# A change to a kernel

A Trainium2 kernel in Tile. Each change is traced through the code before it is run; then its result is given, and at the end why.

## The reference

~~~python
import numpy as np
import jax
import jax.numpy as jnp
def _softmax(x, axis=-1):
    return jax.nn.softmax(x, axis=axis)
def _gelu(x):
    return jax.nn.gelu(x, approximate=True)
def _silu(x):
    return jax.nn.silu(x)
def _sigmoid(x):
    return jax.nn.sigmoid(x)
def _layernorm(x, axis=-1, eps=1e-5):
    m = jnp.mean(x, axis=axis, keepdims=True)
    v = jnp.var(x, axis=axis, keepdims=True)
    return (x - m) / jnp.sqrt(v + eps)
def _scatter_add(tgt, idx, src, axis=0):
    return tgt.at[idx].add(src)
def _segment_sum(src, seg, n):
    return jax.ops.segment_sum(src, seg, n)
kernel_name = 'mk_gnn_preln_d1_gnn_64_194223'
def setup_inputs(seed: int = 0):
    np.random.seed(seed)
    _w = jnp.asarray
    def _rec_inputs():
        import jax
        import jax.numpy as jnp
        _gk = jax.random.key(seed)
        x = -0.000202 + 1 * jax.random.normal(jax.random.fold_in(_gk, 1), (100000, 64), jnp.float32)
        _s = jax.random.randint(jax.random.fold_in(_gk, 2), (1600000,), 0, 100000, jnp.int32)
        _d = jax.random.randint(jax.random.fold_in(_gk, 3), (1600000,), 0, 100000, jnp.int32)
        _loop = jnp.arange(100000, dtype=jnp.int32)
        src = jnp.concatenate([_s, _d, _loop])
        dst = jnp.concatenate([_d, _s, _loop])
        _o = jnp.argsort(dst, stable=True)
        src = src[_o]
        dst = dst[_o]
        return x, src, dst
    x, src, dst = _rec_inputs()
    def _L0_gnn_setup():
        import jax, jax.numpy as jnp
        import numpy as np
        V = 100000
        E = 1600000
        C_IN = 64
        C_OUT = 64
        key = jax.random.key(seed)
        k1, k2, k3, k4, k5 = jax.random.split(key, 5)
        features = jax.random.normal(k1, (V, C_IN), dtype=jnp.float32)
        src = jax.random.randint(k2, (E,), 0, V, dtype=jnp.int32)
        tgt = jnp.sort(jax.random.randint(k3, (E,), 0, V, dtype=jnp.int32))
        W = jax.random.normal(k4, (C_OUT, 2 * C_IN), dtype=jnp.float32) * (1.0 / np.sqrt(2 * C_IN))
        b = jax.random.normal(k5, (C_OUT,), dtype=jnp.float32) * 0.01
        return {'features': features, 'src': src, 'tgt': tgt, 'W': W, 'b': b}
    _L0_gnn_all = _L0_gnn_setup()
    _L0_gnn_in = {k: v for k, v in _L0_gnn_all.items() if k in ('W', 'b', )}
    del _L0_gnn_all
    return {
        "x": x,
        "src": src,
        "dst": dst,
        "L0_gnn_W": _L0_gnn_in["W"],
        "L0_gnn_b": _L0_gnn_in["b"],
    }
def reference(x, src, dst, L0_gnn_W, L0_gnn_b):
    import jax
    import jax.numpy as jnp
    def _L0_gnn_ref(features, src, tgt, W, b):
        import jax, jax.numpy as jnp
        import numpy as np
        V = 100000
        E = 1600000
        C_IN = 64
        C_OUT = 64
        num_v = features.shape[0]
        local = features[tgt]
        nbr = features[src]
        x = jnp.concatenate([local, nbr - local], axis=-1)
        y = jnp.einsum('ec,oc->eo', x, W) + b
        s = jax.ops.segment_sum(y, tgt, num_segments=num_v)
        cnt = jax.ops.segment_sum(jnp.ones((y.shape[0],), y.dtype), tgt, num_segments=num_v)
        cnt = cnt[:, None]
        return jnp.where(cnt > 0, s / jnp.maximum(cnt, 1.0), 0.0)
    h = jnp.maximum(_layernorm(x, axis=-1), 0.0)
    x = x + _L0_gnn_ref(h, src, dst, L0_gnn_W, L0_gnn_b)
    return x
~~~

## The kernel

This version passes the check below. Parts that the changes do not touch are left out, as marked.

~~~python
from contextlib import ExitStack, contextmanager, nullcontext
import numpy as np
import concourse.bacc as bacc
import concourse.bass as bass
import concourse.tile as tile
from concourse import mybir
from concourse._compat import with_exitstack
from concourse.bass import ds
from concourse.bass_utils import run_bass_kernel_spmd
from concourse.masks import make_identity
F32 = mybir.dt.float32
BF16 = mybir.dt.bfloat16
I32 = mybir.dt.int32
I16 = mybir.dt.int16
AF = mybir.ActivationFunctionType
ALU = mybir.AluOpType
AX = mybir.AxisListType
PSUM = bass.MemoryType.PSUM
DRAM = bass.MemoryType.DRAM
POOL = mybir.EngineType.Pool
SP = mybir.EngineType.SP
DVE = mybir.EngineType.DVE
PE = mybir.EngineType.PE
ACT = mybir.EngineType.Activation
P = 128
P = 128
EPS = 1e-5
J = 28
CHUNK = P * J
QUADS = 32, 32
LANES = len(QUADS)
KG = 4
JH = 7
LAG = 3
GATHER = 1150
FILL = 0.055
REST = 4
GAP = 5
DUE = 18
HELD = 3
HOTS = 3
KEPT = 3
JA = 16
W = 4
G = P // W
CH = 256
NT = CH // P
CS = 640
NB = CS // P
NR = 3
REACH = NR * P
SHIFT = CS - REACH
KS = 32
KW = 2 * KS
NO = CH // KS
NX = 2
SLOTS = NX * KS
SPILL = 48
JOIN = 4
BITS = 8
FETCH = 320
PAD = 64
D = 4
BIAS = 0x30000000
END = 0x3A000000
PIECES = 1024, 1024
HEAD = 10
AHEAD = 200
COUNTS = 1
GAIN = 2.0 ** 40
PART = 256
TG = 4
SEG = 32
CUTS = 0, 16, 48, 80, 104, 128
SL = 8
SUB = 8
GP = 4
def f32_of(bits):
    return float(np.array([bits], np.uint32).view(np.float32)[0])
def rows_of(v):
    return -(-(v + 2 * P) // (P * SUB)) * P * SUB
def nodes_per_step(npt):
    return max(t for t in range(4, 29, 4) if npt % t == 0)
def plan(v, e):
    wl = 1 << int(np.log2(33 * CH * 1.05))
    ew = wl - PAD
    nw = sum(QUADS) * W
    return wl, nw, -(-(e - nw * ew) // CHUNK)
@with_exitstack
def gnn_preln(ctx: ExitStack, tc, x, src_w, dst_w, src_p, dst_p, src_a, dst_a, wT, b, out, V, E):
    nc = tc.nc
    R, C = x.shape
    C1 = C + 1
    C3 = 3 * C
    CE = C3 + 1
    CT = C3 + 2
    NPT = R // P
    T = nodes_per_step(NPT)
    NL, _, EW = src_w.shape
    WL = EW + PAD
    BASES = [sum(QUADS[:l]) for l in range(NL)]
    SETS = sum(QUADS)
    NCB = -(-V // CS)
    NE = NCB + 1
    NG = -(-NCB // SL)
    FROM = [*CUTS, NE]
    LEAD = FROM[1]
    NSG = len(FROM) - 1
    KEEP = SEG // TG
    NTB = -(-NCB // TG)
    RT = max(R, NCB * CS)
    NCH = src_p.shape[0]
    NMT = -(-NCH // P)
    NF = src_a.shape[0]
    ASIDE = V + P
    assert NT == 2 and NB == 5 and W * KS == P and 2 * CE + NT <= 512
    assert 2 * C == P and SL % GP == 0 and NCB % GP and max(QUADS) <= G
    assert NCB % JOIN == 1 and SL % JOIN == 0 and SEG % TG == 0
    assert NE - FROM[-2] > 4 * GP and NSG > 1 and NTB - FROM[-2] // TG >= SEG // TG
    assert all(a % SL == 0 and 4 * GP <= z - a <= SEG for a, z in zip(FROM, FROM[1:]))
    consts = ctx.enter_context(tc.tile_pool(name="consts", bufs=1))
    dram = ctx.enter_context(tc.tile_pool(name="dram", bufs=1, space=DRAM))
    hb = dram.tile([R, C], F32, name="hb")
    h3 = dram.tile([RT, CT], BF16, name="h3")
    acc = dram.tile([R, C1], F32, name="acc")
    NBR = -(-(SETS * W + NCH) // P)
    shared = dram.tile([NBR * P, C1], F32, name="shared")
    shared_i = dram.tile([NBR * P, 1], I32, name="shared_i")
    base_f = dram.tile([NMT, P], F32, name="base_f")
    base_i = dram.tile([2, NMT, P], I32, name="base_i")
    wb_d = dram.tile([2, SETS * W, 1], I32, name="wb_d")
    LONG = P * WL + NT * P
    ksort = dram.tile([NL * LONG, 1], I32, name="ksort")
    sr_d = dram.tile([SETS, NCB, 2, P], I16, name="sr_d")
    dt_d = dram.tile([NG, P, SETS, SL * 2 * D], I16, name="dt_d")
    et_d = dram.tile([P, SETS, (NO + NX) * D], I16, name="et_d")
    xs_d = dram.tile([P, SETS, NX], I32, name="xs_d")
    part_d = dram.tile([SETS, P, W, NT * CE], F32, name="part_d")
    tables = dram.tile([NTB, P, TG, NB * CT], BF16, name="tables")
    ident = consts.tile([P, P], F32, name="ident")
    make_identity(nc, ident)
    identb = consts.tile([P, P], BF16, name="identb")
    nc.vector.tensor_copy(identb, ident)
    iota = consts.tile([P, P], F32, name="iota")
    nc.gpsimd.iota(iota, pattern=[[1, P]], base=0, channel_multiplier=0,
                   allow_small_or_imprecise_dtypes=True)
    eps = consts.tile([P, 1], F32, name="eps")
    nc.vector.memset(eps, EPS)
    w_mean = consts.tile([P, 2, C], F32, name="w_mean")
    w_own = consts.tile([P, 2, C], F32, name="w_own")
    nc.vector.memset(w_mean, 0.0)
    nc.vector.memset(w_own, 0.0)
    for i in range(2):
        nc.sync.dma_start(w_own[i * C:i * C + C, i], wT[:C])
        nc.sync.dma_start(w_mean[i * C:i * C + C, i], wT[C:])
    nc.vector.tensor_sub(w_own, w_own, w_mean)
    base_b = consts.tile([P, NMT * P], F32, name="base_b")
    base_r = consts.tile([1, NMT * P], I32, name="base_r")
    pcols = consts.tile([P, NR], F32, name="pcols")
    nc.gpsimd.iota(pcols, pattern=[[P, NR]], base=0, channel_multiplier=1,
                   allow_small_or_imprecise_dtypes=True)
    pcol = pcols[:, 0:1]
    inner = consts.tile([P, 1], F32, name="inner")
    nc.vector.tensor_scalar(inner, pcol, float(P - 1), None, op0=ALU.is_lt)
    wb_r = consts.tile([1, SETS * W], I32, name="wb_r")
    turns = consts.tile([1, 2], I32, name="turns")
    ones = consts.tile([P, 1], F32, name="ones")
    nc.vector.memset(ones, 1.0)
    onesb = consts.tile([P, 1], BF16, name="onesb")
    nc.vector.memset(onesb, 1.0)
    odd = consts.tile([P, 2 + 5 * LANES], F32, name="odd")
    nc.vector.memset(odd, 0.0)
    b_sb = consts.tile([P, C], F32, name="b_sb")
    nc.sync.dma_start(b_sb, b.to_broadcast([P, C]))
    b3 = consts.tile([3 * 32, 2, C], BF16, name="b3")
    nc.vector.memset(b3, 0.0)
    b_part = consts.tile([P, C], BF16, name="b_part")
    for i in range(3):
        nc.vector.tensor_copy(b_part, b_sb)
        nc.vector.tensor_sub(b_sb, b_sb, b_part)
        nc.vector.tensor_copy(b3[32 * i:32 * i + 1], b_part[32 * i:32 * i + 1, None, :].to_broadcast([1, 2, C]))
    ones3 = consts.tile([3 * 32, P], BF16, name="ones3")
    nc.vector.memset(ones3, 1.0)
    x_v = x.rearrange("(p t) c -> p t c", p=P)
    hb_v = hb.rearrange("(p t) c -> p t c", p=P)
    h3_v = h3[:R].rearrange("(p t) c -> p t c", p=P)
    acc_v = acc.rearrange("(p t) c -> p t c", p=P)
    out_v = out.rearrange("(p t) c -> p t c", p=P)
    turns_ps = ctx.enter_context(tc.tile_pool(name="turns_ps", bufs=1, space=PSUM))
    t32 = turns_ps.tile([P, (P + CH) // 2], I32, name="t32")
    turned = {P: t32.bitcast(I16)[:, :P], CH: t32.bitcast(I16)[:, P:]}
    with tc.tile_pool(name="once", bufs=1) as once:
        t16 = once.tile([P, P + CH], I16, name="t16")
# ... lines 194 to 198 left out
    lane_keys = [firsts.enter_context(tc.tile_pool(name="keys0", bufs=1, side="right")).tile([P, WL], F32, name="keys0")]
    def load_keys(l):
        nc.sync.dma_start(lane_keys[l].bitcast(I32)[:, :EW], dst_w[l])
    with tc.tile_pool(name="pre", bufs=2) as pre, tc.tile_pool(name="small", bufs=4) as small, \
            tc.tile_pool(name="pre_ps", bufs=1, space=PSUM) as pre_ps, \
            tc.tile_pool(name="st_ps", bufs=2, space=PSUM) as st_ps:
        xts = {}
        def load_x(t):
            if t < NPT:
                xts[t] = pre.tile([P, T, C], F32, name="xt", bufs=5)
                nc.sync.dma_start(xts[t], x_v[:, t:t + T])
        load_x(0)
        load_x(T)
        zeros = pre.tile([P, T, C1], F32, name="zeros", bufs=1)
# ... lines 213 to 217 left out
        least = small.tile([P, NMT], F32, name="least", bufs=1)
        most = small.tile([P, NMT], F32, name="most", bufs=1)
        nc.vector.memset(least, 0.0)
        nc.vector.memset(most, 0.0)
        def bounds(m):
            n = min(P, NCH - m * P)
            d = pre.tile([P, CHUNK], I32, name="d")
# ... lines 225 to 231 left out
            span = small.tile([P, NMT], F32, name="span", bufs=1)
# ... lines 233 to 235 left out
            l_ps = pre_ps.tile([NMT, 2, P], F32, name="l_ps")
            nc.tensor.transpose(l_ps[:, 0], least, ident)
            nc.tensor.transpose(l_ps[:, 1], most, ident)
            l_f = small.tile([NMT, P], F32, name="l_f", bufs=1)
            nc.vector.tensor_copy(l_f, l_ps[:, 0])
            l_i = small.tile([NMT, 2, P], I32, name="l_i", bufs=1)
# ... lines 242 to 248 left out
        def center(t):
            if t >= NPT:
                return
            load_x(t + 2 * T)
            xt = xts.pop(t)
            st = st_ps.tile([P, 5, T], F32, name="st", bufs=3)
            nc.vector.tensor_reduce(st[:, 0], xt, axis=AX.X, op=ALU.add)
            nc.vector.tensor_scalar_mul(st[:, 1], st[:, 0], 1.0 / C)
            nc.vector.tensor_sub(xt, xt, st[:, 1, :, None].to_broadcast([P, T, C]))
            sq = pre.tile([P, T, C], F32, name="sq", bufs=4)
            nc.scalar.activation(sq, xt, AF.Square)
            begun[t] = xt, st, sq
        center(0)
        for t in range(0, NPT, T):
# ... lines 263 to 268 left out
            parts = pre.tile([P, T, CT], BF16, name="parts", bufs=3)
# ... lines 270 to 281 left out
    with tc.tile_pool(name="few", bufs=1) as few, ExitStack() as early:
        rows = early.enter_context(tc.tile_pool(name="rows", bufs=3))
        index = early.enter_context(tc.tile_pool(name="index", bufs=2))
# ... lines 285 to 287 left out
        def pinned(to):
            traced = nc.cur_bb.bb.instructions
            end = traced[-1]
            yield
            assert nc.cur_bb.bb.instructions is traced
            k = len(traced)
            while traced[k - 1] is not end:
                k -= 1
            for i in traced[k:]:
                if i.engine == to.engine:
                    tc.add_manual_dep(i, to.name, mybir.DependencyInfo(mybir.DependencyClass.NoSync,
                                                                       mybir.DependencyReason.DATA), reason="pinned")
        def after(engine):
            return pinned(last[engine].ins) if engine in last else nullcontext()
        def number(at, engine, most):
            with after(engine):
                return nc.values_load(at, engines=[engine], min_val=0, max_val=most)
        def behind():
            return after(DVE)
        EDGE = P - KS
        def parted(edge, of):
            nc.vector.tensor_copy(edge[EDGE:], of[EDGE:])
            nc.vector.tensor_scalar(of[EDGE:], of[EDGE:], inner[EDGE:], None, op0=ALU.mult)
        def store(base, at, edge, part, n):
            assert cleared
            with after(SP):
                row = nc.values_load(base, engines=[SP], min_val=0, max_val=V)
                last[SP] = nc.sync.dma_start(shared[at], edge)
                nc.sync.dma_start(acc[ds(row + 1, n)].rearrange("(b p) c -> p b c", p=P), part)
# ... lines 317 to 319 left out
        def add_later(due, add):
            later.append((count[0] + due, add))
            later.sort(key=lambda of: of[0])
        def add_now(all_of_them=False):
            while later and cleared and (all_of_them or (later[0][0] <= count[0] and count[0] - count[1] >= GAP)):
                later.pop(0)[1]()
                count[1] = count[0]
        def one_hot(out, numbers, n):
            shape = [out.shape[0], out.shape[1], n // D, D]
            return nc.vector.tensor_tensor(out.rearrange("p k (a d) -> p k a d", d=D),
                                    numbers[:, :, None].to_broadcast(shape),
                                    turned[n].rearrange("p (a d) -> p a d", d=D)[:, None].to_broadcast(shape),
                                    ALU.is_equal)
        def chunks(n):
            def numbers(q):
                k = min(KG, n - q)
                at = slice(q, q + k)
                si = index.tile([P, KG, J], I32, name="si")
                di = index.tile([P, KG, J], I32, name="di", bufs=1)
# ... lines 339 to 342 left out
                rel = index.tile([P, KG, J], F32, name="rel", bufs=1)
                nc.vector.tensor_sub(rel[:, :k], di[:, :k], base_b[:, at][:, :, None].to_broadcast([P, k, J]))
                near = index.tile([P, KG, J, D], I16, name="near")
# ... lines 346 to 348 left out
            def addition(q, sums, edge):
                store(base_r[0:1, q:q + 1], slice(SETS * W + q, SETS * W + q + 1), edge[P - 1:], sums[:, None], P)
# ... lines 351 to 353 left out
            for k in range(n * parts + 1):
                q, part = divmod(k, parts)
                u = q % KG
                if q < n:
                    if u == 0 and part == 0:
                        si, near = ahead
                    hot = rows.tile([P, JH, P], BF16, name="hot", bufs=HOTS)
                    nb = rows.tile([P, JH, CT], BF16, name="nb", bufs=HOTS)
                    with behind():
                        one_hot(hot, near[:, u, part * JH:part * JH + JH], P)
                for j in range(JH):
# ... lines 365 to 370 left out
                    if before is not None and j == HELD:
                        ps = room["ps"].tile([P, 512], F32, name="gp")
                        with after(PE):
                            for i in range(JH):
                                last[PE] = nc.tensor.matmul(ps[:, :CE], lhsT=before[0][:, i], rhs=before[1][:, i, :CE],
                                                            start=i == 0, stop=i == JH - 1)
                        if before[2] == 0:
                            raw = rows.tile([P, parts, CE], F32, name="raw", bufs=2)
                        nc.scalar.copy(raw[:, before[2]], ps[:, :CE])
                        if before[2] == parts - 1:
                            done = before[3], raw
                    if done is not None and (j == HELD - 1 or j == JH - 1 and q == n):
                        sums = rows.tile([P, C1], F32, name="sums", bufs=LAG + 2)
                        edge = rows.tile([P, C1], F32, name="edge", bufs=LAG + 2)
# ... lines 385 to 392 left out
                    if q < n:
                        add_now()
                        yield True
                if u == KG - 2 and part == parts - 1 and q + 2 < n:
                    with behind():
                        ahead = numbers(q + 2)
                if q < n:
                    before = (hot, nb, part, q)
        def drain(events):
            for _ in events:
                pass
        def sort_lane(l, keys, piece, few, ps):
            PIECE = PIECES[l]
            whole = keys.bitcast(I32)
            wb = piece.tile([P, 4], F32, name="wb")
# ... lines 408 to 413 left out
            wb_i = piece.tile([P, 2], I32, name="wb_i")
            nc.vector.tensor_copy(wb_i, wb[:, 0:2])
            mine = slice(BASES[l] * W, (BASES[l] + QUADS[l]) * W)
            for x in range(2):
                for i in range(W):
                    nc.sync.dma_start(wb_d[x, mine].rearrange("(g i) o -> i g o", i=W)[i],
                                      wb_i[i * G:i * G + QUADS[l], x:x + 1])
            nc.sync.dma_start(wb_r[:, mine], wb_d[0, mine].rearrange("w o -> o w"))
            nc.sync.dma_start(shared_i[mine], wb_d[0, mine])
            scratch = piece.tile([P, 6, PART], I32, name="scratch", bufs=1)
# ... lines 424 to 439 left out
            def compare():
                if held:
                    lo, hi, tmp, _ = held.pop()
                    nc.vector.tensor_tensor(lo, tmp, hi, ALU.min)
                    last[DVE] = nc.vector.tensor_tensor(hi, tmp, hi, ALU.max)
            def exchange(lo, hi, tmp, *of):
                if held and any(a < y and x < z for a, z in of for x, y in held[0][3]):
                    compare()
                last[ACT] = nc.scalar.copy(tmp, lo)
                compare()
                held.append((lo, hi, tmp, of))
            def merge(p, k):
                def blocks(b, q, m):
                    r = keys[:, 2 * p * b:2 * p * (b + q)].rearrange("p (b l) -> p b l", l=2 * p)
                    if k < p:
                        r = r[:, :, k:2 * p - k]
                    r = r.rearrange("p b (m s t) -> p b m s t", s=2, t=k)
                    tmp = ps.tile([P, PIECE], F32, name="tmp")
                    exchange(r[:, :, :, 0], r[:, :, :, 1],
                             tmp[:, :q * m * k].rearrange("p (b m t) -> p b m t", b=q, t=k),
                             (2 * p * b, 2 * p * (b + q)))
                def run(a, n):
                    tmp = ps.tile([P, PIECE], F32, name="tmp")
                    exchange(keys[:, a:a + n], keys[:, a + k:a + k + n], tmp[:, :n],
                             (a, a + n), (a + k, a + k + n))
                def groups(a, n):
                    r = keys[:, a:a + 2 * k * n].rearrange("p (m s t) -> p m s t", s=2, t=k)
                    tmp = ps.tile([P, PIECE], F32, name="tmp")
                    exchange(r[:, :, 0], r[:, :, 1], tmp[:, :n * k].rearrange("p (m t) -> p m t", t=k),
                             (a, a + 2 * k * n))
# ... lines 470 to 500 left out
            pos = piece.tile([P, NCB + 2], F32, name="pos", bufs=1)
            nc.vector.memset(pos[:, 0:1], 0.0)
            nc.vector.memset(pos[:, NCB + 1:], float(EW))
            junk = piece.tile([P, 2, wide], BF16, name="junk", bufs=1)
            bound_i = piece.tile([P, NCB + 1], I32, name="bound_i", bufs=1)
            nc.gpsimd.iota(bound_i, pattern=[[CS, NCB + 1]], base=0, channel_multiplier=0)
            nc.vector.tensor_scalar(bound_i, bound_i, 10, BIAS, op0=ALU.logical_shift_left, op1=ALU.bitwise_or)
            bound = piece.tile([P, NCB + 1], F32, name="bound", bufs=1)
            nc.vector.tensor_scalar_mul(bound, bound_i.bitcast(F32), GAIN)
            nth = 0
            def around(c):
                r = next(r for a, z, r in spans if a <= c < z)
                a = min(max(c // 2 * two + c % 2 * (two // 2) - r, 0), WL - 2 * r)
                return slice(a, a + 2 * r)
            def count_next():
                nonlocal nth
                nth += 1
                at = around(nth)
                nc.scalar.activation(junk[:, 0, :at.stop - at.start], keys[:, at], AF.Sign, bias=bound[:, nth:nth + 1],
                                     scale=-GAIN, accum_out=pos[:, nth:nth + 1])
# ... lines 521 to 536 left out
            for t in range(len(tail) + 2 * regions):
                for i in range(regions):
                    q = t - 2 * i
                    if 0 <= q < len(tail):
                        if i < len(tail[q]):
                            part, n = tail[q][i]
                            part()
                            due = min(due + n * COUNTS / PIECE, 4.0)
                            while due >= 1.0 and nth < NCB and around(nth + 1).stop <= ready:
                                count_next()
                                due -= 1.0
                            yield 2.083 * n + 290
                        if q == len(tail) - 1:
# ... lines 550 to 552 left out
                            if a < WL:
                                nc.sync.dma_start(
                                    ksort[l * LONG:l * LONG + P * WL].rearrange("(w l) o -> w (l o)", w=P)[:, a:ready],
                                    keys[:, a:ready].bitcast(I32))
            assert ready == WL and not held
            end = piece.tile([NT, P], F32, name="end", bufs=1)
            nc.vector.memset(end, f32_of(END))
# ... lines 560 to 589 left out
            sizes = piece.tile([P, NCB + 1], F32, name="sizes", bufs=1)
            nc.vector.tensor_sub(sizes, pos[:, 1:], pos[:, :NCB + 1])
            nc.vector.tensor_scalar(flags[:, 3:4], sizes[:, NCB:], float(CH), None, op0=ALU.is_gt)
            size = few.tile([P, NCB], F32, name="size", bufs=LANES)
            nc.vector.tensor_copy(size, sizes[:, :NCB])
            row = few.tile([P, 1], F32, name="row", bufs=LANES)
            nc.gpsimd.iota(row, pattern=[[0, 1]], base=l * LONG, channel_multiplier=WL,
                           allow_small_or_imprecise_dtypes=True)
            at_i = few.tile([P, NCB + NO // 2], I32, name="at_i", bufs=LANES)
# ... lines 599 to 604 left out
        def fill_lane(l, piece, took):
            at_i, row, size = slots[l]
            flags = odd[:, 1 + 5 * l:6 + 5 * l]
            ng = QUADS[l]
            mine = slice(BASES[l], BASES[l] + ng)
            lost = piece.tile([P, NCB], F32, name="lost", bufs=1)
            high = piece.tile([P, NCB], F32, name="high", bufs=1)
            first = piece.tile([P, NCB], I32, name="first", bufs=1)
            nc.gpsimd.iota(first, pattern=[[CS, NCB]], base=BIAS >> 10, channel_multiplier=0)
            off = piece.tile([P, NG * SL], I32, name="off", bufs=1)
# ... lines 615 to 620 left out
            def apart_keys(k, kf):
                m = min(SL, NCB - k * SL)
                n = m // JOIN
                bits = piece.tile([P, BITS, SL], I32, name="bits", bufs=1)
# ... lines 625 to 627 left out
                moved = piece.tile([P, SL // JOIN, JOIN - 1, FETCH], I32, name="moved", bufs=1)
# ... lines 629 to 642 left out
                keys = piece.tile([P, SL, KW], I32, name="keys", bufs=1)
# ... lines 644 to 650 left out
            def fetch(k):
                fetched[k] = kf = piece.tile([P, SL // JOIN, FETCH], I32, name="kf", bufs=2)
                starts = range(k * SL, min(k * SL + SL, NCB), JOIN) if k < NG else [NCB]
                for h, c in enumerate(starts):
                    last[POOL] = nc.gpsimd.indirect_dma_start(
                        out=kf[:, h, :NO * KS if k == NG else FETCH if c + JOIN <= NCB else KW], out_offset=None, in_=ksort,
                        in_offset=bass.IndirectOffsetOnAxis(ap=at_i[:, c:c + 1], axis=0))
                    took()
                    yield
            def spread(numbers, n, to):
                t16 = piece.tile([P, 2 * SL * KS], I16, name="t16", bufs=2)
                nc.vector.transpose(t16[:, :n * KS], numbers)
                t4 = piece.tile([P, G, 2 * SL, D], I16, name="t4", bufs=1)
                nc.scalar.copy(t4[:, :, :n], t16[:, :n * KS].rearrange("p (c g) -> p g c", g=G)[:, :, :, None]
                               .to_broadcast([P, G, n, D]))
                nc.sync.dma_start(to.rearrange("p g (c d) -> p g c d", d=D), t4[:, :ng, :n])
            yield from fetch(0)
            for k in range(NG):
# ... lines 669 to 673 left out
                sr = piece.tile([P, SL, KW], I32, name="sr", bufs=1)[:, :m]
                nc.vector.tensor_scalar(sr, kf, 10, None, op0=ALU.logical_shift_right)
                nc.vector.tensor_tensor(sr, sr, first[:, c0:c0 + m, None].to_broadcast([P, m, KW]), ALU.subtract)
                far = piece.tile([P, SL, KS], I32, name="far", bufs=1)[:, :m]
# ... lines 678 to 683 left out
                s16 = piece.tile([P, SL, KW], I16, name="s16", bufs=2)[:, :m]
# ... lines 685 to 692 left out
                k16 = piece.tile([P, SL * KW], I16, name="k16", bufs=2)
# ... lines 694 to 700 left out
            o16 = piece.tile([P, NO * KS], I16, name="o16", bufs=1)
            nc.vector.tensor_scalar(o16.rearrange("p (c s) -> p c s", s=KW), kf, float(2 * CS), -1.0, op0=ALU.min, op1=ALU.max)
            spread(o16, NO, et_d[:, mine, :NO * D])
            fit = piece.tile([P, NCB, 2], F32, name="fit", bufs=1)
            more = piece.tile([P, NCB, 2], F32, name="more", bufs=1)
            room = piece.tile([P, NCB], F32, name="room", bufs=1)
# ... lines 707 to 714 left out
            over = piece.tile([P, 2 * NCB], F32, name="over", bufs=1)
            nc.vector.tensor_tensor_scan(over, ones.to_broadcast([P, 2 * NCB]), more, 0.0, op0=ALU.mult, op1=ALU.add)
            nc.vector.tensor_scalar(flags[:, 4:5], over[:, 2 * NCB - 1:], float(SPILL), None, op0=ALU.is_gt)
            xno = piece.tile([P, SLOTS], F32, name="xno", bufs=1)
# ... lines 719 to 721 left out
            xpos = piece.tile([P, SLOTS], F32, name="xpos", bufs=1)
# ... lines 723 to 730 left out
            xin = piece.tile([P, SLOTS], F32, name="xin", bufs=1)
            nc.vector.tensor_scalar(xin, xno, -1.0, 1.0, op0=ALU.mult, op1=ALU.add)
            nc.vector.tensor_mul(xpos, xpos, xin)
            xat = piece.tile([P, SLOTS], I32, name="xat", bufs=1)
            nc.vector.tensor_copy(xat, xpos)
            kx = piece.tile([P, SLOTS], I32, name="kx", bufs=1)
# ... lines 737 to 743 left out
            xs = piece.tile([P, SLOTS], I32, name="xs", bufs=1)
            nc.vector.tensor_scalar(xs, kx, 10, None, op0=ALU.logical_shift_right)
            nc.vector.tensor_scalar(xs, xs, float(-(BIAS >> 10)), float(V), op0=ALU.add, op1=ALU.min)
            xT = piece.tile([P, SLOTS], I32, name="xT", bufs=1)
            nc.vector.transpose(xT, xs)
            xg = piece.tile([P, G, NX], I32, name="xg", bufs=1)
# ... lines 750 to 752 left out
            x16 = piece.tile([P, SLOTS], I16, name="x16", bufs=1)
# ... lines 754 to 757 left out
        def quads():
# ... lines 759 to 762 left out
            groups = [(l, x, BASES[l] + u, range(s, min(s + GP, FROM[x + 1])))
                      for l in range(NL) for x in range(NSG) for u in range(QUADS[l])
                      for s in range(FROM[x], FROM[x + 1], GP)]
            def load_table(k, engine):
                m = min(TG, NCB - k * TG)
                tabs[k % KEEP] = tab = stay.tile([P, TG, NB, CT], BF16, name=f"tab{k % KEEP}")
                engine.dma_start(tab[:, :m].rearrange("p c b f -> p (c b f)"),
                                 tables[k][:, :m].rearrange("p c x -> p (c x)"))
            step = 0
            def load_sources(g):
# ... lines 773 to 779 left out
                if s % SL == 0:
                    m = min(SL, NCB - s)
                    srs[q, s // SL] = sr = load.tile([P, SL, 2, P], I16, name="srs", bufs=2)
# ... lines 783 to 785 left out
            def begin(g):
# ... lines 787 to 791 left out
                if s % SL == 0:
                    m = min(SL, NCB - s)
                    dts[q, s // SL] = dt = load.tile([P, SL, 2, D], I16, name="dt")
# ... lines 795 to 797 left out
                if x and k == 3 * GP:
                    prevs[q] = load.tile([P, W, NT * CE], F32, name="prev", bufs=1)
# ... lines 800 to 802 left out
                if k == 0:
                    if q == BASES[l]:
                        spilled[l] = load.tile([P, G, NX], I32, name="xs", bufs=2)
                        with after(SP):
                            last[SP] = nc.sync.dma_start(spilled[l][:, :QUADS[l]].rearrange("p o r -> p (o r)"),
                                                         xs_d[:, q:q + QUADS[l]].rearrange("p o r -> p (o r)"))
                    xs = spilled[l][:, q - BASES[l]]
                    et = load.tile([P, NO + NX, D], I16, name="et", bufs=2)
                    nc.sync.dma_start(et.rearrange("p i d -> p (i d)"), et_d[:, q:q + 1].rearrange("p o i -> p (o i)"))
                    rows_x = load.tile([P, NX, CT], BF16, name="rows_x", bufs=2)
# ... lines 813 to 819 left out
                if k == 4 * GP:
                    owns[q] = load.tile([P, W, NT, CT], BF16, name="own", bufs=1)
# ... lines 822 to 825 left out
            def one_hots(g):
# ... lines 827 to 831 left out
                if c == 0:
                    n = min(SL, NCB - s)
                    gh = hots.tile([P, NR, SL, 2, P], BF16, name="gh", bufs=2)
# ... lines 835 to 841 left out
                dh = hots.tile([P, GP, 2, CH], BF16, name="dh")
# ... lines 843 to 846 left out
                if s + m == NCB:
                    eh = hots.tile([P, GP, 2, CH], BF16, name="dh")
# ... lines 849 to 853 left out
            def picks(g):
# ... lines 855 to 857 left out
                for s in of:
                    if s == NCB:
                        continue
                    gp = g_ps.tile([P, 512], F32, name="gp")
                    gp = gp[:, :2 * CE].rearrange("p (i c) -> p i c", i=2)
                    gs[q, s] = hots.tile([P, 2, CE], BF16, name="gs", bufs=2 * GP)
# ... lines 864 to 870 left out
                    last[ACT] = nc.scalar.copy(gs[q, s], gp)
                    if q == BASES[l] + QUADS[l] - 1 and (s % TG == TG - 1 or s == NCB - 1):
                        k = s // TG + KEEP if x < NSG - 1 else s // TG % KEEP
                        if k < NTB and (l, x) != (NL - 1, NSG - 1):
                            load_table(k, nc.scalar)
                    yield x
            def apart(hot, of, to, **flags):
                for b in range(NT):
                    for i in range(W):
                        at = slice(i * KS, i * KS + KS)
                        nc.tensor.matmul(total[:, i, to(b)], lhsT=hot[at, b * P:b * P + P], rhs=of[at],
                                         start=flags.get("start", False) and b == 0, stop=flags.get("stop", False),
                                         skip_group_check=True)
            def put(x, q, s):
                nonlocal total
                final = x == NSG - 1
                if s == FROM[x] and q in BASES:
                    total = a_ps.tile([P, W, 512], F32, name="total")
                if s < NCB:
                    for i in range(2):
                        apart(dhots[q, s][:, i], gs[q, s][:, i],
                              lambda b: slice(b * CE, b * CE + CE), start=s == FROM[x] and i == 0,
                              stop=not final and s == FROM[x + 1] - 1 and i == 1)
                    if final or s < FROM[x + 1] - 1:
                        return
# ... lines 896 to 901 left out
            def clear():
                while clearing:
                    x, q = clearing.pop()
                    final = x == NSG - 1
                    whole = load.tile([P, W, NT * CE + NT], F32, name="whole", bufs=1)
# ... lines 907 to 920 left out
            def keep(q, whole):
                nc.sync.dma_start(part_d[q], whole[:, :, :NT * CE])
            def close(q, whole):
                sums = load.tile([P, W, NT, C1], F32, name="wsums", bufs=2)
                for i in range(W):
                    for b in range(NT):
                        part = whole[:, i, b * CE:b * CE + CE]
                        nc.vector.scalar_tensor_tensor(part, owns[q][:, i, b, :CE], whole[:, i, NT * CE + b:NT * CE + b + 1],
                                                       part, op0=ALU.mult, op1=ALU.add)
                    both = whole[:, i, :NT * CE].rearrange("p (b c) -> p b c", b=NT)
                    nc.vector.tensor_reduce(sums[:, i, :, :C], both[:, :, :C3].rearrange("p b (s c) -> p b c s", s=3),
                                            axis=AX.X, op=ALU.add)
                nc.vector.tensor_copy(sums[:, :, :, C:],
                                      whole[:, :, :NT * CE].rearrange("p w (b c) -> p w b c", b=NT)[:, :, :, C3:])
                edge = load.tile([P, W, C1], F32, name="wedge", bufs=2)
                parted(edge, sums[:, :, NT - 1])
                for i in range(W):
                    def addition(w=q * W + i, i=i):
                        if w < SETS * W - 1:
                            store(wb_r[0:1, w:w + 1], slice(w, w + 1), edge[P - 1:, i], sums[:, i], CH)
                            return
                        nc.sync.dma_start(shared[w:w + 1], edge[P - 1:, i])
                        at = number(wb_r[0:1, w:w + 1], POOL, V)
                        nc.gpsimd.dma_start(acc[ds(at + 1, CH)].rearrange("(b p) c -> p b c", p=P), sums[:, i],
                                            accum_op=ALU.add)
                    add_later(DUE, addition)
            for k in range(KEEP):
                load_table(k, nc.sync)
            load_sources(0)
            begin(0)
            begin(1)
            one_hots(0)
            drain(picks(0))
            for g in range(len(groups)):
                begin(g + 2)
                one_hots(g + 1)
                clear()
                for x in picks(g + 1):
                    yield x
                    count[0] += 1
                    step += 1
                    while closing and closing[0][0] <= step:
                        close(*closing.pop(0)[1:])
                    while keeping and keeping[0][0] <= step:
                        keep(*keeping.pop(0)[1:])
                    add_now()
                _, x, q, of = groups[g]
                for s in of:
                    put(x, q, s)
            clear()
            for of in closing:
                close(*of[1:])
        slots = {}
        filled = [0] * NL
        ev = chunks(NCH)
        owed = 0.0
        made = 0
        def gathers(more):
            nonlocal owed, made
            owed += more
            while owed >= 1.0:
                if next(ev, None):
                    made += 1
                owed -= 1.0
        def took():
            nonlocal owed
            owed -= 1.0
        def own_part(pool, own_ps):
            zeros = pool.tile([P, T, C1], F32, name="zeros", bufs=1)
            nc.gpsimd.memset(zeros, 0.0)
            yield
            for t in range(0, NPT, T):
                nc.scalar.dma_start(acc_v[:, t:t + T], zeros)
                yield
            cleared.append(True)
            hts = {}
            def load_h(t):
                if t < NPT:
                    hts[t] = pool.tile([P, T, CT], BF16, name="ht")
                    nc.sync.dma_start(hts[t], h3_v[:, t:t + T])
            def turn(t, u):
                t_ps = own_ps.tile([P, SUB // 2, P], F32, name="t_ps")
                for i in range(min(SUB, T - u) // 2):
                    for a in range(2):
                        for k in range(3):
                            nc.tensor.matmul(t_ps[a * C:a * C + C, i], lhsT=hts[t][:, u + 2 * i + a, k * C:k * C + C],
                                             rhs=identb, start=k == 0, stop=k == 2)
                return t_ps
            load_h(0)
            load_h(T)
            yield
            parts = [(t, u) for t in range(0, NPT, T) for u in range(0, T, SUB)]
            t_ps = turn(*parts[0])
            yield
            for at, (t, u) in enumerate(parts):
                n = min(SUB, T - u)
                if u == 0:
                    own = pool.tile([P, T, C], F32, name="own")
                hT = pool.tile([P, SUB // 2, P], F32, name="hT")
                nc.scalar.copy(hT[:, :n // 2], t_ps[:, :n // 2])
                o_ps = own_ps.tile([P, SUB, C], F32, name="o_ps")
                o2 = o_ps.rearrange("p (i a) c -> p i (a c)", a=2)
                for i in range(n // 2):
                    nc.tensor.matmul(o2[:, i], lhsT=ones3, rhs=b3.rearrange("p a c -> p (a c)"), start=True, stop=False)
                    nc.tensor.matmul(o2[:, i], lhsT=hT[:, i], rhs=w_own.rearrange("p a c -> p (a c)"),
                                     start=False, stop=True)
                yield
                nc.scalar.copy(own[:, u:u + n], o_ps[:, :n])
                if u + n == T:
                    nc.sync.dma_start(hb_v[:, t:t + T], own)
                    del hts[t]
                    load_h(t + 2 * T)
                if at + 1 < len(parts):
                    t_ps = turn(*parts[at + 1])
                yield
        def background():
            for l in range(NL):
                with tc.tile_pool(name="fill", bufs=2, side="right") as fill:
                    yield from fill_lane(l, fill, took)
        with tc.tile_pool(name="keys", bufs=1) as big, tc.tile_pool(name="piece", bufs=2) as piece, \
                tc.tile_pool(name="sort_ps", bufs=2, space=PSUM) as ps, tc.tile_pool(name="rows_ps", bufs=1, space=PSUM) as rows_ps, \
                tc.tile_pool(name="own", bufs=2) as own, tc.tile_pool(name="own_ps", bufs=1, space=PSUM) as own_ps:
            room["ps"] = rows_ps
            owns = own_part(own, own_ps)
            for l in range(1, NL):
                lane_keys.append(big.tile([P, WL], F32, name=f"keys{l}"))
            i = 0
            for l in range(NL):
                for ns in sort_lane(l, lane_keys[l], piece, few, ps):
                    if i == AHEAD and l + 1 < NL:
                        load_keys(l + 1)
                    k = i - 40
                    if 0 <= k < NCB:
                        with pinned(last[ACT].ins):
                            nc.scalar.dma_start(tables[k // TG, :, k % TG].rearrange("p (b f) -> p b f", b=NB),
                                                h3[k * CS:(k + 1) * CS].rearrange("(b p) f -> p b f", b=NB))
                    if i >= HEAD and i % 2:
                        next(owns, None)
                    gathers(ns / GATHER)
                    i += 1
            drain(owns)
        firsts.close()
        with tc.tile_pool(name="load", bufs=3) as load, tc.tile_pool(name="hots", bufs=3) as hots, \
                tc.tile_pool(name="g_ps", bufs=3, space=PSUM) as g_ps, \
                tc.tile_pool(name="a_ps", bufs=1, space=PSUM) as a_ps, tc.tile_pool(name="stay", bufs=1) as stay:
            room["ps"] = g_ps
            rest = background()
            while filled[0] < LEAD // SL:
                next(rest)
                gathers(0.5)
            spent = 0.0
            fetches = NL * (NG * SL // JOIN + 1 + SPILL)
            pace = (NCH * J - made + fetches) / (SETS * NCB)
            for x in quads():
                gathers(pace)
                spent += FILL
                while spent >= 1.0:
                    spent -= 1.0
                    with pinned(last["hots"].ins):
                        next(rest, None)
            assert next(rest, None) is None
            drain(ev)
            add_now(True)
    with tc.tile_pool(name="few", bufs=1) as few, tc.tile_pool(name="w_ps", bufs=1, space=PSUM) as wps:
        row = few.tile([1, 3, max(SETS * W, NCH)], F32, name="row")
        wb_m = few.tile([1, SETS * W], I32, name="wb_m")
        nc.sync.dma_start(wb_m, wb_d[1].rearrange("w o -> o w"))
        base_m = few.tile([1, NMT * P], I32, name="base_m")
        nc.sync.dma_start(base_m, base_i[1].rearrange("m p -> (m p)")[None, :])
        for k, (r, m, n) in enumerate(((wb_r, wb_m, SETS * W), (base_r, base_m, NCH))):
            nc.vector.tensor_scalar_add(row[:, 0, :n - 1], r[:, :n - 1], 1.0)
            nc.vector.tensor_tensor(row[:, 0, :n - 1], row[:, 0, :n - 1], m[:, :n - 1], ALU.max)
            nc.vector.tensor_copy(row[:, 1, :n - 1], r[:, 1:n])
            nc.vector.tensor_tensor(row[:, 0, :n - 1], row[:, 1, :n - 1], row[:, 0, :n - 1], ALU.is_lt)
            nc.vector.tensor_scalar(row[:, 1, :n - 1], row[:, 1, :n - 1], float(V), None, op0=ALU.is_lt)
            nc.vector.tensor_mul(row[:, 0, :n - 1], row[:, 0, :n - 1], row[:, 1, :n - 1])
            nc.vector.tensor_reduce(row[:, 2, k:k + 1], row[:, 0, :n - 1], axis=AX.X, op=ALU.max)
        nc.vector.tensor_copy(row[:, 0, 0:1], base_r[:, 0:1])
        nc.vector.tensor_scalar_add(row[:, 1, 0:1], wb_r[:, SETS * W - 2:SETS * W - 1], float(CH))
        nc.vector.tensor_tensor(row[:, 1, 0:1], row[:, 1, 0:1], wb_m[:, SETS * W - 1:], ALU.max)
        nc.vector.tensor_tensor(row[:, 2, 2:3], row[:, 0, 0:1], row[:, 1, 0:1], ALU.is_lt)
        nc.vector.tensor_reduce(odd[0:1, 1 + 5 * LANES:], row[:, 2, 0:3], axis=AX.X, op=ALU.max)
        for q in range(NBR):
            n = min(P, SETS * W + NCH - q * P)
            at = few.tile([P, 1], I32, name="at", bufs=NBR)
            nc.sync.dma_start(at[:n], shared_i[q * P:q * P + n])
            some = few.tile([P, C1], F32, name="some", bufs=NBR)
            nc.scalar.dma_start(some[:n], shared[q * P:q * P + n])
            nc.gpsimd.indirect_dma_start(
                out=acc, out_offset=bass.IndirectOffsetOnAxis(ap=at[:n, 0:1], axis=0),
                in_=some[:n], in_offset=None, compute_op=ALU.add)
        worst = few.tile([P, 1], F32, name="worst")
        nc.vector.tensor_reduce(worst, odd, axis=AX.X, op=ALU.max)
        w_ps = wps.tile([1, P], F32, name="w_ps")
        nc.tensor.transpose(w_ps, worst, ident)
        w_all = few.tile([1, 1], F32, name="w_all")
        nc.vector.tensor_reduce(w_all, w_ps, axis=AX.X, op=ALU.max)
        nc.vector.tensor_copy(turns[:, 0:1], w_all)
        nc.vector.tensor_scalar_mul(turns[:, 1:2], w_all, float(NF))
    n_clear = nc.values_load(turns[0:1, 0:1], min_val=0, max_val=1)
    n_slow = nc.values_load(turns[0:1, 1:2], min_val=0, max_val=NF)
    with tc.tile_pool(name="clear", bufs=1) as one:
        zeros = one.tile([P, T, C1], F32, name="zeros")
        nc.vector.memset(zeros, 0.0)
        with tc.For_i(0, n_clear, 1):
            for t in range(0, NPT, T):
                nc.scalar.dma_start(acc_v[:, t:t + T], zeros)
    with tc.tile_pool(name="any", bufs=2) as edge, tc.tile_pool(name="any_c", bufs=1) as one, \
            tc.tile_pool(name="any_ps", bufs=4, space=PSUM) as edge_ps:
        aside = one.tile([P, 1], F32, name="aside")
        nc.vector.tensor_scalar_add(aside, pcol, float(ASIDE))
        before = one.tile([P, P], F32, name="before")
        nc.vector.tensor_scalar(before, iota, pcol, None, op0=ALU.is_lt)
        with tc.For_i(0, n_slow, 1) as c:
            si = edge.tile([P, JA], I32, name="si")
            nc.sync.dma_start(si, src_a[ds(c, 1)].rearrange("o p j -> p (o j)"))
            di = edge.tile([P, JA], I32, name="di")
            nc.sync.dma_start(di, dst_a[ds(c, 1)].rearrange("o p j -> p (o j)"))
            dr = edge.tile([P, P, JA], I32, name="dr")
            nc.scalar.dma_start(dr.rearrange("q p j -> q (p j)"),
                                dst_a[ds(c, 1)].rearrange("o p j -> o (p j)").to_broadcast([P, P * JA]))
            nb = edge.tile([P, JA, CT], BF16, name="nb")
            for j in range(JA):
                nc.gpsimd.indirect_dma_start(
                    out=nb[:, j], out_offset=None, in_=h3,
                    in_offset=bass.IndirectOffsetOnAxis(ap=si[:, j:j + 1], axis=0))
            same = edge.tile([P, JA, P], BF16, name="same")
            nc.vector.tensor_tensor(same, dr.rearrange("q p j -> q j p"),
                                    di[:, :, None].to_broadcast([P, JA, P]), ALU.is_equal)
            prior = edge.tile([P, JA, P], F32, name="prior")
            nc.vector.tensor_mul(prior, same, before[:, None, :].to_broadcast([P, JA, P]))
            first = edge.tile([P, JA], F32, name="first")
            nc.vector.tensor_reduce(first, prior, axis=AX.X, op=ALU.add)
            nc.vector.tensor_scalar(first, first, 0.0, None, op0=ALU.is_equal)
            to = edge.tile([P, JA], F32, name="to")
            nc.vector.tensor_scalar(to, di, aside, None, op0=ALU.subtract)
            nc.vector.tensor_mul(to, to, first)
            ti = edge.tile([P, JA], I32, name="ti")
            nc.vector.tensor_scalar(ti, to, aside, None, op0=ALU.add)
            for j in range(JA):
                ps = edge_ps.tile([P, CE], F32, name="ps")
                nc.tensor.matmul(ps, lhsT=same[:, j], rhs=nb[:, j, :CE], start=True, stop=True)
                sums = edge.tile([P, C1], F32, name="sums", bufs=4)
                nc.vector.tensor_reduce(sums[:, :C], ps[:, :C3].rearrange("p (s c) -> p c s", s=3), axis=AX.X, op=ALU.add)
                nc.scalar.copy(sums[:, C:], ps[:, C3:])
                nc.gpsimd.indirect_dma_start(
                    out=acc, out_offset=bass.IndirectOffsetOnAxis(ap=ti[:, j:j + 1], axis=0),
                    in_=sums, in_offset=None, compute_op=ALU.add)
    with tc.tile_pool(name="post", bufs=2) as post, tc.tile_pool(name="post_ps", bufs=2, space=PSUM) as post_ps:
        loads = {}
        def load_all(t):
            if t < NPT:
                loads[t] = tuple(post.tile([P, T, w], F32, name=name, bufs=3) for name, w in (("at", C1), ("ht", C), ("xo", C)))
                for tile_, of in zip(loads[t], (acc_v, hb_v, x_v)):
                    nc.sync.dma_start(tile_, of[:, t:t + T])
        load_all(0)
        load_all(T)
        for t in range(0, NPT, T):
            load_all(t + 2 * T)
            at, ht, xo = loads.pop(t)
            cnt = post_ps.tile([P, 2, T], F32, name="cnt", bufs=2)
            nc.vector.tensor_scalar_max(cnt[:, 0], at[:, :, C], 1.0)
            nc.vector.reciprocal(cnt[:, 1], cnt[:, 0])
            mean = post.tile([P, T, C], F32, name="mean")
            nc.vector.tensor_mul(mean, at[:, :, :C], cnt[:, 1, :, None].to_broadcast([P, T, C]))
            some = post.tile([P, T], F32, name="some")
# ... lines 1187 to 1189 left out
            yt = post.tile([P, T, C], F32, name="yt")
            for u in range(0, T, SUB):
                n = min(SUB, T - u)
                c_ps = post_ps.tile([P, SUB // 2, P], F32, name="c_ps")
                for i in range(n // 2):
                    nc.tensor.transpose(c_ps[:, i], mean[:, u + 2 * i:u + 2 * i + 2].rearrange("p a c -> p (a c)"), ident)
                catT = post.tile([P, SUB // 2, P], F32, name="catT", bufs=3)
                nc.scalar.copy(catT[:, :n // 2], c_ps[:, :n // 2])
                y_ps = post_ps.tile([P, SUB, C], F32, name="y_ps")
# ... lines 1199 to 1203 left out
def kernel(x, src, dst, L0_gnn_W, L0_gnn_b):
    x, src, dst = np.asarray(x), np.asarray(src), np.asarray(dst)
    V, C = x.shape
    E = src.shape[0]
    R = rows_of(V)
# ... lines 1209 to 1211 left out
    def padded(a, n, fill):
        whole = np.full((n, *a.shape[1:]), fill, a.dtype)
        whole[:len(a)] = a
        return whole
    def by_lane(a):
        lanes = np.split(a.reshape(sum(QUADS), W, ew), np.cumsum(QUADS)[:-1])
        lanes = [np.concatenate([q, np.repeat(q[-1:], G - len(q), axis=0)]) for q in lanes]
        return np.ascontiguousarray(np.stack(lanes).transpose(0, 2, 1, 3)).reshape(LANES, P, ew)
# ... lines 1220 to 1232 left out
    ins = [nc.dram_tensor(f"in_{n}", a.shape, mybir.dt.from_np(a.dtype), kind="ExternalInput").ap()
           for n, a in arrays.items()]
    out = nc.dram_tensor("out", (R, C), F32, kind="ExternalOutput").ap()
# ... lines 1236 to 1240 left out
~~~

## The check

Each version is built for the chip and then run in the instruction-level simulator with its race detector on. The run must end, and the outputs must be finite and agree with the reference within bounds. A version can fail by a data race, a semaphore race, a deadlock, NaN or inf, wrong values, a read of memory that it has not written, or a refusal by the build. The simulator fills memory that was never written with NaN and refuses most reads of bytes that still belong to an earlier tile. Tile gives a tile its slot at its first write; tiles of one tag take their slots in the order in which the code first writes them, while other ready work may be reordered; a deadlock over slots is found when the kernel is built. The race detector takes semaphore waits and drains, with what follows from them, as order. Queue order serves between TensorE's matmuls and transposes, except in the row-tile case below; on another engine it does not order a compute instruction's write after an earlier compute instruction's read, whatever the distance. It also counts as data races, when nothing orders them, two engines on one PSUM bank and 32-partition quadrant, reads included; two matmuls from different row tiles of one tiling mode into one bank and quadrant; and two Pool instructions in which different Q7 cores both read or both write the same 16 partitions, the cores being counted from each operand's start partition. A wait on an engine's compute instruction covers its earlier compute instructions. Most reads of SBUF or PSUM bytes last written under another tensor's name are refused, padding included.

## Change 1, to the kernel above

~~~diff
--- before.py
+++ after.py
@@ -27,7 +27,7 @@
 EPS = 1e-5
 J = 28
 CHUNK = P * J
-QUADS = 32, 32
+QUADS = 32, 32, 28
 LANES = len(QUADS)
 KG = 4
 JH = 7
@@ -63,7 +63,7 @@
 D = 4
 BIAS = 0x30000000
 END = 0x3A000000
-PIECES = 1024, 1024
+PIECES = 1024, 1024, 1024
 HEAD = 10
 AHEAD = 200
 COUNTS = 1
@@ -1046,8 +1046,8 @@
                 lane_keys.append(big.tile([P, WL], F32, name=f"keys{l}"))
             i = 0
             for l in range(NL):
-                for ns in sort_lane(l, lane_keys[l], piece, few, ps):
-                    if i == AHEAD and l + 1 < NL:
+                for n, ns in enumerate(sort_lane(l, lane_keys[l], piece, few, ps)):
+                    if n == AHEAD and l + 1 < NL:
                         load_keys(l + 1)
                     k = i - 40
                     if 0 <= k < NCB:
~~~

### Trace

1. Hunks in order.
 - `QUADS = 32, 32, 28`: LANES 3, SETS 92, BASES [0, 32, 64]. It touches `odd`, `wb_r`, `few` tags with `bufs=LANES`, every DRAM tile sized by SETS or NL, and NCH through `plan`.
 - `PIECES` gains a third entry, read as `PIECES[l]`.
 - The sort loop counts `n` per lane; `n == AHEAD` triggers `load_keys(l + 1)`. A third 32 KiB keys tile appears in `big`.

2. Numbers. `wl = 1 << int(log2(8870.4))` = 8192, and ew = 8128. nw goes from 256 to 368. Left-over edges are 3300000 - 2991104 = 308896, so NCH falls from 341 to 87 and NMT from 3 to 1. NCB = 157, NG = 20, FROM = 0, 16, 48, 80, 104, 128, 158. The printed asserts hold: 157 % 4 = 1, max(QUADS) = 32 = G, 158 - 128 = 30 > 16.

3. Are keys1 and keys2 loaded before sorting? The old `i == AHEAD` fires once, in lane 0. Now lane 0 at n = 200 loads keys1, lane 1 at n = 200 loads keys2, and lane 2 is stopped by `l + 1 < NL`. Lane 0 must exceed 200 yields, or the old kernel would never have loaded keys1; lane 1 has the same length and PIECE. `lane_keys.append` runs for both beforehand, and each tile is distinct. The table copy still uses the global `i`, so k covers 0 to 156 once. Closed.

4. Does the sort phase fit? Per partition: consts about 5984, few about 4032, rows about 22624 (hot 5376, nb 8160, raw 6208, sums and edge 2880), index 3584, three keys 98304, own 47488 (zeros 7296, ht 21760, own 14336, hT 4096), printed piece tiles about 9.3 KB. That makes about 191 KB of the 212992 bytes left by the 16 KiB carveout, which the Trainium skill's SBUF page gives as about 208 KiB. `junk` has an unprinted `wide`. About 21 KB remain for it. No exact total can be formed; nothing printed breaks the limit.

5. Does the quads phase grow? few +1344, wb_r +448, odd +32, base_b and base_r -1024 each: a net shrink. PSUM is unchanged: the sort's tmp takes 4 banks, rows_ps 1, own_ps 2, turns_ps 1, which is 8.

6. Partial lane of 28. `by_lane` repeats the last window up to G = 32, so all 128 partitions hold data. `wb_i[i * G:i * G + QUADS[l]]` stores 28 rows per i into `mine` of 112 entries. `spread` stores `t4[:, :ng, :n]`, and spilled loads use `:QUADS[l]`, read at u < 28. Widths agree. `row` has base 2 * 1048832 and tops out near 3.14 million, exact in fp32; `ksort` has NL * LONG rows.

7. NMT = 1: `l_ps` is [1, 2, 128], and the transpose of [128, 1] gives [1, 128], legal. `bounds(0)` has n = 87; the old last pass had 85, also partial, over memset least and most. In `chunks`, numbers(84) has k = 3, and u reaches 2 at q = 86. Closed as far as printed.

8. Gathers: 87 * 28 = 2436, and three sorts may nearly exhaust `ev`. `next(ev, None)` tolerates the end, and `made` counts only true events. Left-over additions stay in `later`, called by quads or `add_now(True)`; sums and edge are not allocated again afterwards. No slot cycle is seen.

9. Does background filling keep up? Steps are 92 * 157 - 4 = 14440, the first four being drained by `drain(picks(0))`, and * 0.055 gives 794 background steps. Lane 1 begins near step 5024 after 276, lane 2 near 10048 after 552. One lane's yields are not counted here, and `assert next(rest, None) is None` does not test them: the printed yields are bare and give None too; the yields in `apart_keys` are partly left out.

10. Rotation with three lanes: `xs` has bufs 2, so lane 2 takes lane 0's slot, whose sets end before lane 1's. Tables reload at the last set of each segment, with k = s // TG % 8 after the final one, for lanes 0 and 1; `(l, x) != (NL - 1, NSG - 1)` stops only lane 2. `total` is taken when q is in BASES, 64 included.

11. Tail: `row` is max(368, 87) wide; NBR = ceil(455 / 128) = 4, matching shared and shared_i. `odd[0:1, 16:]` is the 17th column, written whole.

12. No fault found. The riskiest new access is the sort of keys2, closed by `if n == AHEAD and l + 1 < NL:`. A residual risk is hidden space in `piece`, a refusal at build. The forecast is a pass.

Verdict before the run: it passes the check (chance of passing: 76 in 100).

### Result

The version passed the check. It also gave the right result on a Trainium2 chip.

## Why change 1 passed

A near version read memory that it had not written, or went out of bounds:

~~~text
RuntimeError: Attempt to read data for sbuf tensor keys2_749 (id: 119) accessed memory that's potentially conflicting with
  - sq_659 (line 258, id: 111)
  - sq_676 (line 258, id: 113)
  - parts_682 (line 269, id: 114)
  - parts_699 (line 269, id: 116)
  - parts_710 (line 269, id: 117)
~~~

From that version to this one:

~~~diff
--- before.py
+++ after.py
@@ -28,5 +28,5 @@
 J = 28
 CHUNK = P * J
-QUADS = 32, 32, 27
+QUADS = 32, 32, 28
 LANES = len(QUADS)
 KG = 4
@@ -1047,6 +1047,6 @@
             i = 0
             for l in range(NL):
-                for ns in sort_lane(l, lane_keys[l], piece, few, ps):
-                    if i == AHEAD and l + 1 < NL:
+                for n, ns in enumerate(sort_lane(l, lane_keys[l], piece, few, ps)):
+                    if n == AHEAD and l + 1 < NL:
                         load_keys(l + 1)
                     k = i - 40
~~~

The place most easily broken is the load of the third lane's keys. `load_keys(l)` is the only printed load of a lane's keys from `dst_w[l]`. In this version `n` restarts with each lane's `enumerate(sort_lane(...))`, so `if n == AHEAD and l + 1 < NL:` fires at n = 200 in lane 0 (loading keys1) and in lane 1 (loading keys2), before lane 2 sorts.

The near version tests `i == AHEAD`, and `i` runs on across lanes. It equals 200 once, in lane 0, so keys1 is loaded and `load_keys(2)` is never called. Lane 2 then sorts a tile whose window was never loaded. The message names a read of `keys2_749` against `sq` and `parts`, tiles of the closed `pre` pool, whose bytes keys2 likely took over. The rule comes from the check: most reads of bytes still belonging to an earlier tile are refused.

With two lanes the single firing was enough, which protected the old condition. The other differing line, 27 to 28 sets, does not decide whether keys2 is loaded. This version passed the check and gave the right result on the chip; the near version on a chip is not run.

The trace in hindsight. Step 3 decided it: it counted one firing of the old test and two of the new, which is the near version's fault. Recounted: 368 windows of 8128 leave 308896 edges, 87 chunks; 14440 steps at 0.055 give 794; NBR is 4. The pass settles the doubt left open about the hidden space in `piece` (step 4). That step leaned on left-out lines. Step 3's equal yield count for lane 1 rested partly on left-out lines of `sort_lane` as well.

To carry over. When a loop over lanes gains a third lane, check that a prefetch triggered by a counter fires once for each later lane; a counter that runs on across lanes meets its constant once.
